# A change to a kernel

A Trainium2 kernel in raw Bass. Each change is traced through the code before it is run; then its result is given, and at the end why.

## The inputs

From the reference program:

~~~python
kernel_name = 'mk_gnn_resnorm_d1_gnn_r8_1375a5'
_drawn_inputs = setup_inputs
def setup_inputs(seed: int=0):
    np.random.seed(seed)
    _w = jnp.asarray
    def _rec_inputs():
        import jax
        import jax.numpy as jnp
        _gk = jax.random.key(seed)
        x = -0.000202 + 1 * jax.random.normal(jax.random.fold_in(_gk, 1), (6250, 128), jnp.float32)
        _s = jax.random.randint(jax.random.fold_in(_gk, 2), (50000,), 0, 6250, jnp.int32)
        _d = jax.random.randint(jax.random.fold_in(_gk, 3), (50000,), 0, 6250, jnp.int32)
        _loop = jnp.arange(6250, dtype=jnp.int32)
        src = jnp.concatenate([_s, _d, _loop])
        dst = jnp.concatenate([_d, _s, _loop])
        _o = jnp.argsort(dst, stable=True)
        src = src[_o]
        dst = dst[_o]
        edge_type_40 = jax.random.randint(jax.random.fold_in(_gk, 13), (106250,), 0, 40, jnp.int32)
        return (x, src, dst, edge_type_40)
    x, src, dst, edge_type_40 = _rec_inputs()
    def _L0_gnn_setup():
        import jax, jax.numpy as jnp
        import numpy as np
        N, E, D, R = (6250, 200000, 128, 40)
        DIFFUSION_STEPS = 1
        key = jax.random.key(seed)
        ks = jax.random.split(key, 8)
        return {'h': jax.random.normal(ks[0], (N, D), dtype=jnp.float32), 'rFeatures': jax.random.normal(ks[1], (R, D), dtype=jnp.float32), 'relation_weights': jax.random.normal(ks[2], (R, D, D), dtype=jnp.float32) * (1.0 / np.sqrt(D)), 'loop_weight': jax.random.normal(ks[3], (D, D), dtype=jnp.float32) * (1.0 / np.sqrt(D)), 'norm': jax.random.uniform(ks[4], (N, 1), dtype=jnp.float32), 'edge_src': jax.random.randint(ks[5], (E,), 0, N, dtype=jnp.int32), 'edge_dst': jax.random.randint(ks[6], (E,), 0, N, dtype=jnp.int32), 'edge_type': jax.random.randint(ks[7], (E,), 0, R, dtype=jnp.int32)}
    _L0_gnn_all = _L0_gnn_setup()
    _L0_gnn_in = {k: v for k, v in _L0_gnn_all.items() if k in ('rFeatures', 'relation_weights', 'loop_weight')}
    del _L0_gnn_all
    return {'x': x, 'src': src, 'dst': dst, 'edge_type_40': edge_type_40, 'L0_gnn_rFeatures': _L0_gnn_in['rFeatures'], 'L0_gnn_relation_weights': _L0_gnn_in['relation_weights'], 'L0_gnn_loop_weight': _L0_gnn_in['loop_weight']}
def setup_inputs(seed=0):
    import zlib
    import numpy as np
    out = dict(_drawn_inputs(seed))
    spreads = {}
    factors = {}
    for name, (base, spread) in spreads.items():
        noise = np.random.default_rng([zlib.crc32(name.encode()), seed]).standard_normal(out[name].shape)
        drawn = base * np.exp(spread * noise) if base else spread * noise
        out[name] = jnp.asarray(drawn.astype(out[name].dtype))
    for name, factor in factors.items():
        out[name] = (out[name] * factor).astype(out[name].dtype)
    return out
~~~

## The kernel

This version passes the check below. Parts that the changes do not touch are left out, as marked.

~~~python
from contextlib import ExitStack
import concourse.bass as bass
from concourse import mybir
ALU = mybir.AluOpType
AX = mybir.AxisListType
F32 = mybir.dt.float32
BF16 = mybir.dt.bfloat16
FP16 = mybir.dt.float16
I32 = mybir.dt.int32
F32R = mybir.dt.float32r
P = 128
N, E, D, R = 6250, 106250, 128, 40
EPS = 1e-05
BANK = 512
BLOCK = P
BLOCKS = -(-N // BLOCK)
LAST_ROWS = N - (BLOCKS - 1) * BLOCK
TPB = 17
TILES = BLOCKS * TPB
FULL = E // P
REST = E - FULL * P
assert TILES * P >= E
WIN = 12
COLS = R + 1
SEGS = 4
SEG = BLOCK + WIN
AHEAD = 5
COLS_T = TILES + TPB
POS = 20
POS_LOAD = 4
ROUND_SHIFT = 10
ROUND_MULT = -(-(1 << ROUND_SHIFT) // SEGS)
assert all(b * ROUND_MULT >> ROUND_SHIFT == b // SEGS for b in range(BLOCKS + 1))
HOTS = 9
HALF = 8
HALVES = [range(0, HALF), range(HALF, TPB)]
BANKS = 6
REUSE = 5
assert AHEAD >= REUSE
PAIR = 2
assert HALF % PAIR == 0
SAFE = 10
SUMS_FROM = 13
SUMS_LATE = 12
LAST_LATE = 8
LAST_SUMS_FROM = 11
LAST_SHARE = 3
FIN_LAST_AT = 10
FIN_AT, DEG_AT = 8, 16
LN_STEPS = 9
W_LOAD = 5
W_LOADS = R // W_LOAD + 1
CHECKS = 7
CLEARS = range(0, 1), range(1, 2)
USED = -(-E // P)
RAW = 2 * TPB
GROUPS = -(-TPB // 2)
HIGH_AHEAD = 4
LOW_AHEAD = 3
LAST = BLOCKS - 1
FREE_W = 25
PLAIN_BLOCKS = 5
PLAIN = PLAIN_BLOCKS * TPB
X_PARTS = 125
X_ROWS = N // X_PARTS
STAGE = 5
STAGES = X_ROWS // STAGE
assert X_PARTS * STAGE * STAGES == N
STAGE_AT = {0: (2, 5, 8, 11, 14), 1: (2, 5, 8, 11)}
STAGED_FIRST = 1
G_NODES = 448
G_CHUNKS = BLOCKS * BLOCK // G_NODES
G_RELS = 4
G_GROUPS = R // G_RELS
G_SETUP = 2
G_STEPS = 3 + R + 3 * G_CHUNKS
assert G_CHUNKS * G_NODES == BLOCKS * BLOCK and G_GROUPS * G_RELS == R
PARTS = 2
assert STAGED_FIRST + sum(len(v) for v in STAGE_AT.values()) == STAGES and PLAIN_BLOCKS >= 4
assert USED > LAST * TPB + SUMS_FROM and R % W_LOAD == 0 and FREE_W % W_LOAD == 0
def bank_of(k):
    return k % BANKS
assert all(bank_of(k) != bank_of(n % TPB) for k in range(TPB) for n in range(k + 1, k + REUSE))
def hot_of(k):
    return HOTS - 1 if k == TPB - 1 else k % (HOTS - 1)
def build(nc, x, src_main, src_rest, dst_main, dst_rest, type_main, type_rest, r_features, relation_w, loop_w, out):
    with ExitStack() as ctx:
        x_parts = nc.dram_tensor("x_parts", [N, PARTS * D], F32, kind="Internal").ap()
        def sb(name, shape, dt):
            return ctx.enter_context(nc.sbuf_tensor(name, shape, dt))
        def psum(name, shape, dt=F32):
            return ctx.enter_context(nc.psum_tensor(name, shape, dt))
        def sem(name):
            return ctx.enter_context(nc.semaphore(name))
        w = sb("w", [P, COLS, D], F32)
        loop = sb("loop", [P, D], F32)
        ident = sb("ident", [P, P], F32)
        ones = sb("ones", [P, P], F32)
# ... lines 99 to 106 left out
        def pieces(flat):
            at = 0
            while True:
                cols = yield (flat[:, at - cols:at] if at else None)
                at += cols
                assert at <= flat.shape[1]
        def pieces_in(flat):
            made = pieces(flat)
            next(made)
            return made.send
# ... lines 117 to 120 left out
        after = piece(TILES)
# ... lines 122 to 133 left out
        rows = sb("rows", [P, TPB, PARTS, D], F32R)
        x_in = sb("x_in", [X_PARTS, STAGE, D], F32)
        x_out = sb("x_out", [X_PARTS, 2, STAGE, PARTS, D], F32R)
        hot = sb("hot", [P, HOTS, R * WIN], F32R)
        hot_node = sb("hot_node", [P, TPB, WIN], BF16)
        hot_type = sb("hot_type", [P, TPB, P], BF16)
        cnt_last = sb("cnt_last", [P, LAST_ROWS], F32)
        agg_sb = sb("agg_sb", [P, BLOCK], F32)
        cnt_sb = sb("cnt_sb", [P, BLOCK], F32)
        deg = sb("deg", [P, 1], F32)
        deg_root = sb("deg_root", [P, 1], F32)
        var_eps = sb("var_eps", [P, 1], F32)
        var_root = sb("var_root", [P, 1], F32)
        norm = sb("norm", [P, 1], F32)
        h_sb = sb("h_sb", [P, D], F32)
        x_blk = sb("x_blk", [P, D], F32)
        y_sb = sb("y_sb", [P, D], F32)
        y_sum = sb("y_sum", [P, 1], F32)
        y_mid = sb("y_mid", [P, D], F32)
        rstd = sb("rstd", [P, 1], F32)
        out_sb = sb("out_sb", [P, D], F32)
        banks = [psum(f"win_ps{b}", [P, BANK]) for b in range(BANKS)]
        win_ps = [b[:, 0:COLS * WIN].rearrange("p (r n) -> p r n", n=WIN) for b in banks]
        agg_ps = psum("agg_ps", [P, BLOCK])
        fin_ps = psum("fin_ps", [P, D + 1])
        last_agg_ps = banks[3][:, 0:LAST_ROWS]
        last_fin_ps = banks[4][:, 0:D + 1]
        g_prod_ps = banks[5]
        g_turn_ps, g_agg_ps, g_cnt_ps = (
            banks[b][:, 0:n] for b, n in ((2, P), (3, G_NODES), (4, G_NODES)))
        broken_ps = fin_ps[0:1, 0:CHECKS]
        lo_ps = banks[0:2]
        edges_loaded = sem("edges_loaded")
        first_src_loaded = sem("first_src_loaded")
        src_loaded = sem("src_loaded")
        heads_loaded = sem("heads_loaded")
        w_loaded = sem("w_loaded")
# ... lines 171 to 200 left out
        hot_ready = sem("hot_ready")
        tile_done = sem("tile_done")
        copied = sem("copied")
        added = sem("added")
        merged = sem("merged")
        cleared = sem("cleared")
        sums_done = sem("sums_done")
        agg_ready = sem("agg_ready")
        fin_done = sem("fin_done")
        ln = sem("ln")
        rooted = sem("rooted")
        x_blk_loaded = sem("x_blk_loaded")
        stored = sem("stored")
        last_counted = sem("last_counted")
        def at_least(eng, s, v):
            if not isinstance(v, int) or v > 0:
                eng.wait_ge(s, v)
        def known(i, low):
            return not isinstance(i, int) or i >= low
        def known_less(i, high):
            return not isinstance(i, int) or i < high
        def seg_start(eng, block):
            if isinstance(block, int):
                return block % SEGS * SEG
            return eng.snap((block % SEGS) * SEG, min_val=0, max_val=(SEGS - 1) * SEG)
        def clear_ring(copy, segs):
            for s in segs:
                copy(ring[:, :, s * SEG:s * SEG + WIN], zeros[:])
                ins = copy(ring[:, :, s * SEG + BLOCK:(s + 1) * SEG], zeros[:])
            ins.then_inc(ring_zero, 1)
        def tiles_of(i):
            return min(TPB, USED - i * TPB) if isinstance(i, int) else TPB
        def group_of(t):
            return t // TPB * GROUPS + t % TPB // 2
        def pair_ahead(i, k, by):
            j = k // 2 + by
            return (i, j) if j < GROUPS else (i + 1, j - GROUPS)
        def stage_of(i, k):
            return STAGED_FIRST + sum(len(STAGE_AT[b]) for b in range(i)) + STAGE_AT[i].index(k)
        def pair_rows(i, j):
            n = min(2 * j + 2, tiles_of(i)) - 2 * j
            at = slice(2 * j, 2 * j + n)
            if isinstance(i, int):
                start = i % 2 * TPB + 2 * j
                return at, raw[:, start:start + n]
            start = (i % 2) * TPB + 2 * j
            return at, raw[:, bass.ds(start, n)]
        def window(eng, regs, i, k):
            if k % POS_LOAD == 0:
                n = min(POS_LOAD, TPB - k)
                at = i * POS + k
                eng.load(regs[k:k + n], pos[0:1, at:at + n] if isinstance(i, int) else pos[0:1, bass.ds(at, n)])
            return eng.snap(regs[k], min_val=0, max_val=SEGS * SEG - WIN)
        def path(eng, in_order, in_general):
            eng.wait_ge(path_known, 1)
            which = eng.alloc_register(f"path_{eng.engine.name}")
            eng.load(which, general[0:1, 0:1])
            with eng.If_eq(which, 0):
                in_order()
            with eng.Else():
                in_general()
        def g_tiles(tile):
            def loop_on(eng):
                tile(0)
                with eng.Fori(1, TILES) as t:
                    tile(t)
            return loop_on
        def column(t):
            return slice(t, t + 1) if isinstance(t, int) else bass.ds(t, 1)
        def nodes(c):
            return slice(c * BLOCK, (c + 1) * BLOCK) if isinstance(c, int) else bass.ds(c * BLOCK, BLOCK)
        def g_finish(eng, step):
            step(3, False, False, False, True)
            with eng.Fori(4, BLOCKS + 1) as i:
                step(i, False, False, False, True)
            for i in range(BLOCKS + 1, BLOCKS + 3):
                step(i, False, False, False, True)
# ... lines 278 to 290 left out
            def stage_load(n):
                sp.dma_start(x_in[:], x_v[:, n * STAGE:(n + 1) * STAGE]).then_inc(stage_loaded, 16)
# ... lines 293 to 306 left out
            def in_order():
                for n in range(STAGES):
                    sp.wait_ge(stage_low, n + 1)
                    if n + 1 < STAGES:
                        stage_load(n + 1)
                    sp.dma_start(parts_v[:, n * STAGE:(n + 1) * STAGE], x_out[:, n % 2].bitcast(F32)).then_inc(
                        staged[n % 2], 16)
            def g_load(t):
                if not isinstance(t, int):
                    sp.wait_ge(g_step, t * G_STEPS + G_SETUP)
                sp.dma_start(g_src[:], src[:, column(t)]).then_inc(g_idx, 16)
            path(sp, in_order, lambda: g_tiles(g_load)(sp))
        @block.gpsimd
        def _(pool):
# ... lines 321 to 333 left out
            def gather(t):
# ... lines 335 to 338 left out
                if t >= PLAIN:
                    if t == PLAIN:
                        for h in range(2):
                            pool.wait_ge(staged[h], len(range(h, STAGES, 2)) * 16)
                    pool.wait_ge(tile_done, t - TPB + 1)
                    pool.indirect_dma_start(
# ... lines 345 to 354 left out
            def in_order():
                pool.wait_ge(src_loaded, 2 * 16)
                for t in range(TPB, USED):
                    gather(t)
            def g_gather():
                pool.indirect_dma_start(g_rows, None, x, bass.IndirectOffsetOnAxis(ap=g_src[:], axis=0)).then_inc(
                    g_gathered, 16)
            def in_general():
                for k in range(TPB):
                    pool.wait_ge(gathered[k], 16)
                pool.wait_ge(g_step, G_SETUP)
                pool.wait_ge(g_idx, 16)
                g_gather()
                want, then = (pool.alloc_register(f"g_want{n}") for n in range(2))
                pool.reg_mov(then, 2 * 16)
                with pool.Fori(1, TILES):
                    pool.reg_mov(want, then)
                    pool.wait_ge(g_idx, want)
                    pool.reg_add(then, want, 16)
                    g_gather()
            path(pool, in_order, in_general)
        @block.scalar
        def _(act):
# ... lines 378 to 387 left out
            def stage_high_part(n):
                act.wait_ge(stage_loaded, (n + 1) * 16)
                if n >= 2:
                    act.wait_ge(staged[n % 2], n // 2 * 16)
                nc.scalar.copy(x_out[:, n % 2, :, 0], x_in[:]).then_inc(stage_high, 1)
            def high(i, j):
                at, whole = pair_rows(i, j)
                for k in range(at.start, at.stop):
                    act.wait_ge(gathered[k], (i + 1) * 16)
                nc.scalar.copy(rows[:, at, 0], whole).then_inc(high_done, 1)
            regs = [act.alloc_register(f"act_pos{k}") for k in range(TPB)]
            def step(i, tiles, sums, late, fin):
                if tiles and isinstance(i, int):
                    act.wait_ge(pos_ready, 16)
                for k in range(TPB):
                    if tiles and k < tiles_of(i):
                        t = i * TPB + k
                        if k % 2 == 0:
                            ahead, j = pair_ahead(i, k, HIGH_AHEAD)
                            if isinstance(ahead, int) and ahead < PLAIN_BLOCKS:
                                high(ahead, j)
                        if k == 0:
                            if isinstance(i, int) and i == 0:
                                act.wait_ge(ring_zero, len(CLEARS))
                            if known(i, 1):
                                act.wait_ge(cleared, i)
                        if isinstance(i, int) and k in STAGE_AT.get(i, ()):
                            stage_high_part(stage_of(i, k))
                        start = window(act, regs, i, k)
                        act.wait_ge(tile_done, t + 1)
                        at_least(act, copied, t)
                        nc.scalar.copy(ring[:, :, bass.ds(start + 1, WIN - 1)],
                                       win_ps[bank_of(k)][:, :, 1:WIN]).then_inc(copied, 1)
                    if late and k == 8:
                        c = i - 2
                        if known(i, 3):
                            act.wait_ge(merged, i - 2)
                        at_least(act, fin_done, c)
                        if not tiles or not known(i, 3):
                            act.wait_ge(copied, min(i * TPB, USED))
                            act.wait_ge(added, min(i * TPB, USED))
                        s = seg_start(act, c)
                        nc.scalar.copy(cnt_sb[:], ring[:, R, bass.ds(s, BLOCK)] if not isinstance(s, int) else
                                       ring[:, R, s:s + BLOCK]).then_inc(agg_ready, 1)
                    if late and k == (SUMS_LATE - 1 if known_less(i, LAST) else LAST_LATE):
                        act.wait_ge(sums_done, i - 1)
                        nc.scalar.copy(agg_sb[:], agg_ps[:]).then_inc(agg_ready, 1)
                    if fin:
                        c = i - 3
                        if k == 5:
                            act.wait_ge(ln, c * LN_STEPS + 1)
                            nc.scalar.sqrt(deg_root[:], deg[:]).then_inc(rooted, 1)
                        if k == 10 and known_less(i, BLOCKS + 2):
                            act.wait_ge(ln, c * LN_STEPS + 4)
                            nxt = x[(c + 1) * P:min((c + 2) * P, N), :] if isinstance(c, int) else x[
                                bass.ds((c + 1) * P, P), :]
                            act.dma_start(x_blk[0:nxt.shape[0], :], nxt).then_inc(x_blk_loaded, 16)
                        if k == 12:
                            act.wait_ge(ln, c * LN_STEPS + 7)
                            nc.scalar.sqrt(var_root[:], var_eps[:]).then_inc(rooted, 1)
                        if k == 16:
                            act.wait_ge(ln, (c + 1) * LN_STEPS)
                            to = out[c * P:min((c + 1) * P, N), :] if isinstance(c, int) else out[bass.ds(c * P, P), :]
                            act.dma_start(to, out_sb[0:to.shape[0], :]).then_inc(stored, 16)
            def g_turn(t):
                act.wait_ge(g_turned, t + 1)
                nc.scalar.copy(g_rows_t, g_turn_ps).then_inc(g_copied, 1)
            def g_finish_step(i, tiles, sums, late, fin):
                c = i - 3
                act.wait_ge(g_step, G_SETUP + TILES * G_STEPS)
                at_least(act, fin_done, c)
                nc.scalar.copy(cnt_sb[:], g_cnt[:, nodes(c)]).then_inc(agg_ready, 1)
                act.wait_ge(sums_done, c + 1)
                nc.scalar.copy(agg_sb[:], agg_ps[:]).then_inc(agg_ready, 1)
                step(i, tiles, sums, late, fin)
            def in_general():
                g_tiles(g_turn)(act)
                g_finish(act, g_finish_step)
            def root_of_degree(c):
                act.wait_ge(ln, c * LN_STEPS + 1)
                nc.scalar.sqrt(deg_root[:], deg[:]).then_inc(rooted, 1)
            def next_x(c):
                n = min(P, N - (c + 1) * P)
                act.wait_ge(ln, c * LN_STEPS + 4)
                act.dma_start(x_blk[0:n, :], x[(c + 1) * P:(c + 1) * P + n, :]).then_inc(x_blk_loaded, 16)
            def root_and_store(c):
                n = min(P, N - c * P)
                act.wait_ge(ln, c * LN_STEPS + 7)
                nc.scalar.sqrt(var_root[:], var_eps[:]).then_inc(rooted, 1)
                act.wait_ge(ln, (c + 1) * LN_STEPS)
                act.dma_start(out[c * P:c * P + n, :], out_sb[0:n, :]).then_inc(stored, 16)
            def drain():
                s = seg_start(act, LAST - 1)
                act.wait_ge(merged, LAST - 1)
                act.wait_ge(fin_done, LAST - 1)
                nc.scalar.copy(cnt_sb[:], ring[:, R, s:s + BLOCK]).then_inc(agg_ready, 1)
                root_of_degree(LAST - 2)
                act.wait_ge(merged, LAST)
                s = seg_start(act, LAST)
                nc.scalar.copy(cnt_last[:], ring[:, R, s:s + LAST_ROWS]).then_inc(agg_ready, 1)
                next_x(LAST - 2)
                root_and_store(LAST - 2)
                act.wait_ge(sums_done, LAST)
                nc.scalar.copy(agg_sb[:], agg_ps[:]).then_inc(agg_ready, 1)
                root_of_degree(LAST - 1)
                next_x(LAST - 1)
                root_and_store(LAST - 1)
                root_of_degree(LAST)
                act.wait_ge(sums_done, LAST + 1)
                nc.scalar.copy(agg_sb[:, 0:LAST_ROWS], last_agg_ps).then_inc(agg_ready, 1)
                root_and_store(LAST)
            def in_order():
                for n in range(STAGED_FIRST):
                    stage_high_part(n)
                for j in range(HIGH_AHEAD):
                    high(0, j)
                run(act, step)
                drain()
# ... lines 506 to 508 left out
        def _(dve):
            done = [0]
            def chain(ins):
                done[0] += 1
                ins.then_inc(meta, 1)
                dve.wait_ge(meta, done[0])
            nc.vector.memset(zeros[:], 0.0).then_inc(zeros_done, 1)
            nc.vector.memset(hot_type[:, :, R:], 0.0).then_inc(types_padded, 1)
            dve.wait_ge(iota_done, 1)
            nc.vector.tensor_copy(iota[:], iota_i)
# ... lines 519 to 549 left out
            for n, (op, limit) in enumerate(((ALU.is_lt, 0), (ALU.is_gt, 0), (ALU.is_gt, WIN - 1), (ALU.is_gt, WIN - 1),
                                             (ALU.is_gt, 1), (ALU.is_lt, -1), (ALU.is_lt, 0))):
                ins = nc.vector.tensor_scalar(broken[:, n:n + 1], worst[:, n:n + 1], float(limit), None, op)
            ins.then_inc(broken_done, 1)
            dve.wait_ge(broken_summed, 1)
            chain(nc.vector.reduce_sum(broken_sum[:], broken_ps, AX.X))
# ... lines 556 to 560 left out
            nc.vector.scalar_tensor_tensor(out=pos_2d[:, tiles], in0=rounds[:, tiles], scalar=-float(SEGS * SEG),
                                           in1=head_off[:, tiles], op0=ALU.mult, op1=ALU.add).then_inc(pos_done, 1)
            dve.wait_ge(const_done, 2)
            dve.wait_ge(loop_loaded, 16)
            nc.vector.tensor_tensor(loop[:], loop[:], ident[:], ALU.add).then_inc(loop_done, 1)
            regs = [dve.alloc_register(f"dve_pos{k}") for k in range(TPB)]
            def stage_low_part(n):
                dve.wait_ge(stage_high, n + 1)
                nc.vector.tensor_tensor(x_out[:, n % 2, :, 1], x_in[:], x_out[:, n % 2, :, 0].bitcast(F32),
                                        ALU.subtract).then_inc(stage_low, 1)
            def low(i, j):
                at, whole = pair_rows(i, j)
                dve.wait_ge(high_done, i * GROUPS + j + 1)
                nc.vector.tensor_tensor(rows[:, at, 1], whole, rows[:, at, 0].bitcast(F32), ALU.subtract).then_inc(low_done, 1)
            def one_hot(t, buffer):
                nc.vector.tensor_scalar(hot[:, buffer], iota[:], key_f[:, column(t)], None, ALU.is_equal).then_inc(
                    hot_ready, 1)
            def one_hot_types(i, h):
                ks, t = HALVES[h], i * TPB + HALVES[h][0]
                n = len(ks)
                ts = slice(t, t + n) if isinstance(t, int) else bass.ds(t, n)
                at = slice(ks[0], ks[0] + n)
                nc.vector.tensor_tensor(
                    hot_node[:, at], iota[:, 0:WIN].unsqueeze(1).to_broadcast([P, n, WIN]),
                    rel_f[:, ts].unsqueeze(2).to_broadcast([P, n, WIN]), ALU.is_equal)
                nc.vector.tensor_tensor(
                    hot_type[:, at, 0:R], iota[:, 0:R].unsqueeze(1).to_broadcast([P, n, R]),
                    typ_f[:, ts].unsqueeze(2).to_broadcast([P, n, R]), ALU.is_equal).then_inc(types_ready, 1)
            def finish(c, k, ps=fin_ps, n=P):
                if k == 3:
                    if ps is fin_ps:
                        dve.wait_ge(fin_done, c + 1)
                    else:
                        dve.wait_ge(last_counted, 1)
                    nc.vector.tensor_scalar(deg[0:n], ps[0:n, D:D + 1], 1.0, None, ALU.max).then_inc(ln, 1)
                if k == 6:
                    dve.wait_ge(rooted, 2 * c + 1)
                    nc.vector.reciprocal(norm[:], deg_root[:]).then_inc(ln, 1)
                if k == 7:
                    dve.wait_ge(ln, c * LN_STEPS + 2)
                    if ps is not fin_ps:
                        dve.wait_ge(fin_done, c + 1)
                    nc.vector.tensor_scalar(h_sb[0:n], ps[0:n, 0:D], norm[0:n], 0.0, ALU.mult, ALU.max).then_inc(ln, 1)
                if k == 8:
                    dve.wait_ge(ln, c * LN_STEPS + 3)
                    dve.wait_ge(x_blk_loaded, (c + 1) * 16)
                    nc.vector.tensor_tensor(y_sb[:], h_sb[:], x_blk[:], ALU.add).then_inc(ln, 1)
                if k == 9:
                    dve.wait_ge(ln, c * LN_STEPS + 4)
                    nc.vector.reduce_sum(y_sum[:], y_sb[:], AX.X).then_inc(ln, 1)
                if k == 10:
                    dve.wait_ge(ln, c * LN_STEPS + 5)
                    nc.vector.tensor_scalar(y_mid[:], y_sb[:], float(D), y_sum[:], ALU.mult, ALU.subtract).then_inc(ln, 1)
                if k == 11:
                    dve.wait_ge(ln, c * LN_STEPS + 6)
                    nc.vector.tensor_tensor_reduce(out=h_sb[:], in0=y_mid[:], in1=y_mid[:], scale=1.0 / D ** 3, scalar=EPS,
                                                   op0=ALU.mult, op1=ALU.add, accum_out=var_eps[:]).then_inc(ln, 1)
                if k == 13:
                    dve.wait_ge(rooted, 2 * c + 2)
                    nc.vector.reciprocal(rstd[:], var_root[:]).then_inc(ln, 1)
                if k == 14:
                    dve.wait_ge(ln, c * LN_STEPS + 8)
                    at_least(dve, stored, c * 16)
                    nc.vector.tensor_scalar(out_sb[:], y_mid[:], rstd[:], 1.0 / D, ALU.mult, ALU.mult).then_inc(ln, 1)
            def merge(i, tiles):
                dve.wait_ge(added, i * TPB + SAFE if tiles else USED)
                if not tiles:
                    dve.wait_ge(copied, USED)
                head, tail = seg_start(dve, i - 1), seg_start(dve, i - 2)
                nc.vector.tensor_tensor(
                    ring[:, :, bass.ds(head, WIN)], ring[:, :, bass.ds(head, WIN)],
                    ring[:, :, bass.ds(tail + BLOCK, WIN)], ALU.add).then_inc(merged, 1)
            def clear(i):
                if known(i, 2):
                    dve.wait_ge(merged, i - 1)
                    dve.wait_ge(sums_done, i - 1)
                    dve.wait_ge(agg_ready, 2 * (i - 2) + 1)
                old = seg_start(dve, i - 2)
                nc.vector.tensor_copy(ring[:, :, bass.ds(old, WIN)], zeros[:])
                nc.vector.tensor_copy(ring[:, :, bass.ds(old + BLOCK, WIN)], zeros[:]).then_inc(cleared, 1)
            def step(i, tiles, sums, late, fin):
                c = i - 3
                for k in range(TPB):
                    if sums and known(i, 2) and k == SAFE:
                        merge(i, tiles)
                    if tiles and k < tiles_of(i):
                        t = i * TPB + k
                        if k % 2 == 0:
                            ahead, j = pair_ahead(i, k, LOW_AHEAD)
                            if isinstance(ahead, int) and ahead < PLAIN_BLOCKS:
                                low(ahead, j)
                        if k == 4:
                            one_hot_types(i, 1)
                        if k == 14 and known_less(i, LAST):
                            clear(i)
                        if k == 13 and known_less(i, LAST):
                            one_hot_types(i + 1, 0)
                        if known_less(t + AHEAD, USED):
                            one_hot(t + AHEAD, hot_of((k + AHEAD) % TPB))
                        if isinstance(i, int) and k in STAGE_AT.get(i, ()):
                            stage_low_part(stage_of(i, k))
                        start = window(dve, regs, i, k)
                        dve.wait_ge(copied, t + 1)
                        at_least(dve, added, t)
                        if k == 0 and known(i, 1):
                            dve.wait_ge(cleared, i)
                        a = ring[:, :, bass.ds(start, 1)]
                        nc.vector.tensor_tensor(a, a, win_ps[bank_of(k)][:, :, 0:1], ALU.add).then_inc(added, 1)
                    if fin:
                        finish(c, k)
            def drain():
                merge(LAST + 1, False)
                for c in range(LAST - 2, LAST):
                    for k in range(TPB):
                        finish(c, k)
                for k in range(TPB):
                    finish(LAST, k, last_fin_ps, LAST_ROWS)
            def in_order():
                one_hot_types(0, 0)
                for t in range(AHEAD):
                    one_hot(t, hot_of(t))
                for n in range(STAGED_FIRST):
                    stage_low_part(n)
                for j in range(LOW_AHEAD):
                    low(0, j)
                dve.wait_ge(pos_ready, 16)
                dve.wait_ge(ring_zero, len(CLEARS))
                run(dve, step)
                drain()
            def g_tile(t):
                n = [t * G_STEPS + G_SETUP]
                def then(ins):
                    n[0] = n[0] + 1
                    ins.then_inc(g_step, 1)
                    dve.wait_ge(g_step, n[0])
                then(nc.vector.tensor_scalar(g_mask, iota[:, 0:R], typ_f[:, column(t)], None, ALU.is_equal))
# ... lines 697 to 714 left out
            def in_general():
                dve.wait_ge(stage_loaded, 16)
                dve.wait_ge(pos_ready, 16)
                dve.wait_ge(ring_zero, len(CLEARS))
                nc.vector.memset(g_agg, 0.0).then_inc(g_step, 1)
                nc.vector.memset(g_cnt, 0.0).then_inc(g_step, 1)
                dve.wait_ge(g_step, G_SETUP)
                g_tiles(g_tile)(dve)
                g_finish(dve, step)
            path(dve, in_order, in_general)
        @block.tensor
        def _(pe):
# ... lines 727 to 729 left out
            for b in range(2):
                ins = nc.tensor.matmul(lo_ps[b][:, 0:half], ones[0:1, :], dst_f[0:1, b * half:(b + 1) * half],
                                       start=True, stop=True)
            ins.then_inc(lo_spread, 1)
            pe.wait_ge(broken_done, 1)
            nc.tensor.matmul(broken_ps, ones[:, 0:1], broken[:], start=True, stop=True).then_inc(broken_summed, 1)
            pe.wait_ge(types_padded, 1)
            def tile(i, k):
                t = i * TPB + k
                if k % PAIR == 0:
                    if k in (0, HALF):
                        pe.wait_ge(types_ready, 2 * i + 1 + k // HALF)
                    pair = range(k, min(k + PAIR, tiles_of(i)))
                    last = i * TPB + pair[-1]
                    if known(last, REUSE):
                        pe.wait_ge(added, last - REUSE + 1)
                    else:
                        pe.wait_ge(hot_ready, last + 1)
                    for n in pair:
                        nc.tensor.matmul(banks[bank_of(n)][:, R * WIN:COLS * WIN], hot_type[:, n], hot_node[:, n],
                                         start=True, stop=True)
                if not known_less(i, PLAIN_BLOCKS) or not isinstance(i, int):
                    pe.wait_ge(gathered[k], (i + 1) * 16)
                elif k % 2 == 0:
                    pe.wait_ge(low_done, i * GROUPS + k // 2 + 1)
                for part in range(PARTS):
                    ins = nc.tensor.matmul(banks[bank_of(k)][:, 0:R * WIN], rows[:, k, part, :], hot[:, hot_of(k)],
                                           start=False, stop=(part == PARTS - 1), skip_group_check=True)
                ins.then_inc(tile_done, 1)
            slots = TPB - SUMS_FROM + SUMS_LATE
            late_from = COLS * (TPB - SUMS_FROM) // slots
            def relations(rs, seg):
                for r in rs:
                    ins = nc.tensor.matmul(agg_ps[:], w[:, r, :], ring[:, r, bass.ds(seg, BLOCK)], start=(r == 0),
                                           stop=(r == COLS - 1))
                if COLS - 1 in rs:
                    ins.then_inc(sums_done, 1)
            def slot(n):
                return range(COLS * n // slots, COLS * (n + 1) // slots)
            def late_slot(n):
                left = COLS - late_from
                return range(late_from + left * n // LAST_LATE, late_from + left * (n + 1) // LAST_LATE)
            def finish_sums(c):
                pe.wait_ge(agg_ready, 2 * (c + 1))
                at_least(pe, ln, (c - 1) * LN_STEPS + 3)
                if isinstance(c, int) and c == 0:
                    pe.wait_ge(loop_done, 1)
                nc.tensor.matmul(fin_ps[:, D:D + 1], cnt_sb[:], ones[:, 0:1], start=True, stop=True)
                nc.tensor.matmul(fin_ps[:, 0:D], agg_sb[:], loop[:], start=True, stop=True).then_inc(fin_done, 1)
            def step(i, tiles, sums, late, fin):
                if late:
                    last_seg = seg_start(pe, i - 2)
                if sums:
                    seg = seg_start(pe, i - 1)
                for k in range(TPB):
                    if tiles and k < tiles_of(i):
                        tile(i, k)
                    if fin and k == 2:
                        finish_sums(i - 3)
                    if known_less(i, LAST):
                        if late and k < SUMS_LATE:
                            relations(slot(TPB - SUMS_FROM + k), last_seg)
                        if sums and k == SUMS_FROM:
                            sums_from(i)
                        if sums and k >= SUMS_FROM:
                            relations(slot(k - SUMS_FROM), seg)
                    elif tiles:
                        if k < LAST_LATE:
                            relations(late_slot(k), last_seg)
                        if k == FIN_LAST_AT:
                            finish_sums(i - 2)
                        if k == LAST_SUMS_FROM:
                            sums_from(i)
                        if LAST_SUMS_FROM <= k < tiles_of(i):
                            at = (k - LAST_SUMS_FROM) * LAST_SHARE
                            relations(range(at, at + LAST_SHARE), seg)
            def sums_from(i):
                if known(i, 2):
                    pe.wait_ge(merged, i - 1)
                else:
                    pe.wait_ge(added, i * TPB + SAFE)
                    pe.wait_ge(w_loaded, W_LOADS * 16)
                at_least(pe, agg_ready, 2 * (i - 1))
            def drain():
                done = (tiles_of(LAST) - LAST_SUMS_FROM) * LAST_SHARE
                relations(range(done, COLS), seg_start(pe, LAST - 1))
                seg = seg_start(pe, LAST)
                pe.wait_ge(merged, LAST)
                for r in range(COLS):
                    if r == FIN_AT:
                        pe.wait_ge(agg_ready, 2 * LAST + 1)
                        finish_sums(LAST - 1)
                    if r == DEG_AT:
                        nc.tensor.matmul(last_fin_ps[0:LAST_ROWS, D:D + 1], cnt_last[:], ones[:, 0:1], start=True,
                                         stop=True).then_inc(last_counted, 1)
                    ins = nc.tensor.matmul(last_agg_ps, w[:, r, :], ring[:, r, seg:seg + LAST_ROWS], start=(r == 0),
                                           stop=(r == COLS - 1))
                ins.then_inc(sums_done, 1)
                pe.wait_ge(agg_ready, 2 * LAST + 2)
                nc.tensor.matmul(last_fin_ps[0:LAST_ROWS, 0:D], agg_sb[:, 0:LAST_ROWS], loop[:], start=True,
                                 stop=True).then_inc(fin_done, 1)
            def g_tile(t):
                pe.wait_ge(g_gathered, (t + 1) * 16)
                nc.tensor.transpose(g_turn_ps, g_rows, ident[:]).then_inc(g_turned, 1)
                pe.wait_ge(g_copied, t + 1)
                for j in range(G_GROUPS):
                    at_least(pe, g_step, t * G_STEPS + G_SETUP + 3 + j * G_RELS)
                    nc.tensor.matmul(g_prod_ps[:], g_rows_t,
                                     w[:, j * G_RELS:(j + 1) * G_RELS, :].rearrange("p r f -> p (r f)"),
                                     start=True, stop=True).then_inc(g_products, 1)
                for q in range(G_CHUNKS):
                    pe.wait_ge(g_step, t * G_STEPS + G_SETUP + 3 + R + 3 * q + 1)
                    nc.tensor.matmul(g_agg_ps, g_msg, g_hot, start=True, stop=True)
                    nc.tensor.matmul(g_cnt_ps, g_type, g_hot, start=True, stop=True).then_inc(g_parts, 1)
            def g_finish_step(i, tiles, sums, late, fin):
                c = i - 3
                pe.wait_ge(g_step, G_SETUP + TILES * G_STEPS)
                at_least(pe, agg_ready, 2 * c)
                nc.tensor.matmul(agg_ps[:], w[:, R, :], g_cnt[:, nodes(c)], start=True, stop=False)
                nc.tensor.matmul(agg_ps[:], ident[:], g_agg[:, nodes(c)], start=False, stop=True).then_inc(sums_done, 1)
                step(i, tiles, sums, late, fin)
            def in_general():
                pe.wait_ge(w_loaded, W_LOADS * 16)
                g_tiles(g_tile)(pe)
                g_finish(pe, g_finish_step)
            def in_order():
                run(pe, step)
                drain()
            path(pe, in_order, in_general)
def run(eng, step):
    for i in range(BLOCKS):
        step(i, True, i >= 1, i >= 2, i >= 3)
_OUT = (N, D)
def kernel(x, src, dst, edge_type_40, L0_gnn_rFeatures, L0_gnn_relation_weights, L0_gnn_loop_weight):
# ... lines 864 to 875 left out
    args = [nc.dram_tensor(k, a.shape, mybir.dt.from_np(a.dtype), kind="ExternalInput").ap() for k, a in arrays.items()]
    out = nc.dram_tensor("out", _OUT, F32, kind="ExternalOutput").ap()
# ... lines 878 to 881 left out
~~~

## The check

Each version is built for the chip and then run in the instruction-level simulator with its race detector on. The run must end, and the outputs must be finite and agree with the reference within bounds. A version can fail by a data race, a semaphore race, a deadlock, NaN or inf, wrong values, a read of memory that it has not written, or a refusal by the build. The simulator fills memory that was never written with NaN and refuses most reads of bytes that still belong to an earlier tile.

## Change 1, to the kernel above

~~~diff
--- before.py
+++ after.py
@@ -24,19 +24,18 @@
 COLS = R + 1
 SEGS = 4
 SEG = BLOCK + WIN
-AHEAD = 5
+AHEAD = 7
 COLS_T = TILES + TPB
 POS = 20
 POS_LOAD = 4
 ROUND_SHIFT = 10
 ROUND_MULT = -(-(1 << ROUND_SHIFT) // SEGS)
 assert all(b * ROUND_MULT >> ROUND_SHIFT == b // SEGS for b in range(BLOCKS + 1))
-HOTS = 9
+HOTS = 8
 HALF = 8
 HALVES = [range(0, HALF), range(HALF, TPB)]
-BANKS = 6
-REUSE = 5
-assert AHEAD >= REUSE
+BANKS = 7
+assert AHEAD >= BANKS and HOTS > AHEAD
 PAIR = 2
 assert HALF % PAIR == 0
 SAFE = 10
@@ -45,7 +44,7 @@
 LAST_LATE = 8
 LAST_SUMS_FROM = 11
 LAST_SHARE = 3
-FIN_LAST_AT = 10
+FIN_TILE, FIN_LAST_TILE = 3, 11
 FIN_AT, DEG_AT = 8, 16
 LN_STEPS = 9
 W_LOAD = 5
@@ -78,11 +77,21 @@
 PARTS = 2
 assert STAGED_FIRST + sum(len(v) for v in STAGE_AT.values()) == STAGES and PLAIN_BLOCKS >= 4
 assert USED > LAST * TPB + SUMS_FROM and R % W_LOAD == 0 and FREE_W % W_LOAD == 0
-def bank_of(k):
-    return k % BANKS
-assert all(bank_of(k) != bank_of(n % TPB) for k in range(TPB) for n in range(k + 1, k + REUSE))
-def hot_of(k):
-    return HOTS - 1 if k == TPB - 1 else k % (HOTS - 1)
+def bank_users():
+    users = []
+    for t in range(USED):
+        i, k = divmod(t, TPB)
+        users.append(("tile", t))
+        if k == FIN_TILE and i >= 3:
+            users.append(("fin", i - 3))
+        if k == FIN_LAST_TILE and i == LAST:
+            users.append(("fin", LAST - 2))
+    return users + [("fin", LAST - 1)]
+USERS = bank_users()
+BANK_OF = {user: n % BANKS for n, user in enumerate(USERS)}
+LAST_USER = {user: USERS[n - BANKS] for n, user in enumerate(USERS) if n >= BANKS}
+def bank_of(t):
+    return BANK_OF["tile", t]
 def build(nc, x, src_main, src_rest, dst_main, dst_rest, type_main, type_rest, r_features, relation_w, loop_w, out):
     with ExitStack() as ctx:
         x_parts = nc.dram_tensor("x_parts", [N, PARTS * D], F32, kind="Internal").ap()
@@ -145,6 +154,7 @@
         var_eps = sb("var_eps", [P, 1], F32)
         var_root = sb("var_root", [P, 1], F32)
         norm = sb("norm", [P, 1], F32)
+        fin_sb = sb("fin_sb", [P, D + 1], F32)
         h_sb = sb("h_sb", [P, D], F32)
         x_blk = sb("x_blk", [P, D], F32)
         y_sb = sb("y_sb", [P, D], F32)
@@ -154,14 +164,17 @@
         out_sb = sb("out_sb", [P, D], F32)
         banks = [psum(f"win_ps{b}", [P, BANK]) for b in range(BANKS)]
         win_ps = [b[:, 0:COLS * WIN].rearrange("p (r n) -> p r n", n=WIN) for b in banks]
+        def fin_ps(c):
+            return banks[BANK_OF["fin", c]][:, 0:D + 1]
         agg_ps = psum("agg_ps", [P, BLOCK])
-        fin_ps = psum("fin_ps", [P, D + 1])
-        last_agg_ps = banks[3][:, 0:LAST_ROWS]
-        last_fin_ps = banks[4][:, 0:D + 1]
+        free_banks = [b for b in range(BANKS) if b != BANK_OF["fin", LAST - 1]]
+        last_agg_ps = banks[free_banks[0]][:, 0:LAST_ROWS]
+        last_fin_ps = banks[free_banks[1]][:, 0:D + 1]
         g_prod_ps = banks[5]
         g_turn_ps, g_agg_ps, g_cnt_ps = (
             banks[b][:, 0:n] for b, n in ((2, P), (3, G_NODES), (4, G_NODES)))
-        broken_ps = fin_ps[0:1, 0:CHECKS]
+        g_fin_ps = banks[6][:, 0:D + 1]
+        broken_ps = banks[2][0:1, 0:CHECKS]
         lo_ps = banks[0:2]
         edges_loaded = sem("edges_loaded")
         first_src_loaded = sem("first_src_loaded")
@@ -207,6 +220,7 @@
         sums_done = sem("sums_done")
         agg_ready = sem("agg_ready")
         fin_done = sem("fin_done")
+        fin_copied = sem("fin_copied")
         ln = sem("ln")
         rooted = sem("rooted")
         x_blk_loaded = sem("x_blk_loaded")
@@ -417,7 +431,11 @@
                         act.wait_ge(tile_done, t + 1)
                         at_least(act, copied, t)
                         nc.scalar.copy(ring[:, :, bass.ds(start + 1, WIN - 1)],
-                                       win_ps[bank_of(k)][:, :, 1:WIN]).then_inc(copied, 1)
+                                       win_ps[bank_of(t)][:, :, 1:WIN]).then_inc(copied, 1)
+                    if fin and tiles and k == FIN_TILE:
+                        copy_fin(i - 3, fin_ps(i - 3))
+                    if fin and tiles and not known_less(i, LAST) and k == FIN_LAST_TILE:
+                        copy_fin(LAST - 2, fin_ps(LAST - 2))
                     if late and k == 8:
                         c = i - 2
                         if known(i, 3):
@@ -449,6 +467,10 @@
                             act.wait_ge(ln, (c + 1) * LN_STEPS)
                             to = out[c * P:min((c + 1) * P, N), :] if isinstance(c, int) else out[bass.ds(c * P, P), :]
                             act.dma_start(to, out_sb[0:to.shape[0], :]).then_inc(stored, 16)
+            def copy_fin(c, ps):
+                act.wait_ge(fin_done, c + 1)
+                at_least(act, ln, (c - 1) * LN_STEPS + 3)
+                nc.scalar.copy(fin_sb[:], ps).then_inc(fin_copied, 1)
             def g_turn(t):
                 act.wait_ge(g_turned, t + 1)
                 nc.scalar.copy(g_rows_t, g_turn_ps).then_inc(g_copied, 1)
@@ -459,6 +481,7 @@
                 nc.scalar.copy(cnt_sb[:], g_cnt[:, nodes(c)]).then_inc(agg_ready, 1)
                 act.wait_ge(sums_done, c + 1)
                 nc.scalar.copy(agg_sb[:], agg_ps[:]).then_inc(agg_ready, 1)
+                copy_fin(c, g_fin_ps)
                 step(i, tiles, sums, late, fin)
             def in_general():
                 g_tiles(g_turn)(act)
@@ -489,6 +512,7 @@
                 root_and_store(LAST - 2)
                 act.wait_ge(sums_done, LAST)
                 nc.scalar.copy(agg_sb[:], agg_ps[:]).then_inc(agg_ready, 1)
+                copy_fin(LAST - 1, fin_ps(LAST - 1))
                 root_of_degree(LAST - 1)
                 next_x(LAST - 1)
                 root_and_store(LAST - 1)
@@ -586,10 +610,10 @@
                 nc.vector.tensor_tensor(
                     hot_type[:, at, 0:R], iota[:, 0:R].unsqueeze(1).to_broadcast([P, n, R]),
                     typ_f[:, ts].unsqueeze(2).to_broadcast([P, n, R]), ALU.is_equal).then_inc(types_ready, 1)
-            def finish(c, k, ps=fin_ps, n=P):
-                if k == 3:
-                    if ps is fin_ps:
-                        dve.wait_ge(fin_done, c + 1)
+            def finish(c, k, ps=fin_sb, n=P):
+                if k == 4:
+                    if ps is fin_sb:
+                        dve.wait_ge(fin_copied, c + 1)
                     else:
                         dve.wait_ge(last_counted, 1)
                     nc.vector.tensor_scalar(deg[0:n], ps[0:n, D:D + 1], 1.0, None, ALU.max).then_inc(ln, 1)
@@ -598,7 +622,7 @@
                     nc.vector.reciprocal(norm[:], deg_root[:]).then_inc(ln, 1)
                 if k == 7:
                     dve.wait_ge(ln, c * LN_STEPS + 2)
-                    if ps is not fin_ps:
+                    if ps is not fin_sb:
                         dve.wait_ge(fin_done, c + 1)
                     nc.vector.tensor_scalar(h_sb[0:n], ps[0:n, 0:D], norm[0:n], 0.0, ALU.mult, ALU.max).then_inc(ln, 1)
                 if k == 8:
@@ -656,7 +680,7 @@
                         if k == 13 and known_less(i, LAST):
                             one_hot_types(i + 1, 0)
                         if known_less(t + AHEAD, USED):
-                            one_hot(t + AHEAD, hot_of((k + AHEAD) % TPB))
+                            one_hot(t + AHEAD, (t + AHEAD) % HOTS)
                         if isinstance(i, int) and k in STAGE_AT.get(i, ()):
                             stage_low_part(stage_of(i, k))
                         start = window(dve, regs, i, k)
@@ -665,7 +689,7 @@
                         if k == 0 and known(i, 1):
                             dve.wait_ge(cleared, i)
                         a = ring[:, :, bass.ds(start, 1)]
-                        nc.vector.tensor_tensor(a, a, win_ps[bank_of(k)][:, :, 0:1], ALU.add).then_inc(added, 1)
+                        nc.vector.tensor_tensor(a, a, win_ps[bank_of(t)][:, :, 0:1], ALU.add).then_inc(added, 1)
                     if fin:
                         finish(c, k)
             def drain():
@@ -678,7 +702,7 @@
             def in_order():
                 one_hot_types(0, 0)
                 for t in range(AHEAD):
-                    one_hot(t, hot_of(t))
+                    one_hot(t, t % HOTS)
                 for n in range(STAGED_FIRST):
                     stage_low_part(n)
                 for j in range(LOW_AHEAD):
@@ -739,21 +763,24 @@
                 if k % PAIR == 0:
                     if k in (0, HALF):
                         pe.wait_ge(types_ready, 2 * i + 1 + k // HALF)
-                    pair = range(k, min(k + PAIR, tiles_of(i)))
-                    last = i * TPB + pair[-1]
-                    if known(last, REUSE):
-                        pe.wait_ge(added, last - REUSE + 1)
+                    pair = range(t, i * TPB + min(k + PAIR, tiles_of(i)))
+                    before = [LAST_USER["tile", n] for n in pair if ("tile", n) in LAST_USER]
+                    if len(before) == len(pair):
+                        pe.wait_ge(added, max(n + 1 for kind, n in before if kind == "tile"))
                     else:
-                        pe.wait_ge(hot_ready, last + 1)
+                        pe.wait_ge(hot_ready, pair[-1] + 1)
+                    for kind, c in before:
+                        if kind == "fin":
+                            pe.wait_ge(fin_copied, c + 1)
                     for n in pair:
-                        nc.tensor.matmul(banks[bank_of(n)][:, R * WIN:COLS * WIN], hot_type[:, n], hot_node[:, n],
-                                         start=True, stop=True)
+                        nc.tensor.matmul(banks[bank_of(n)][:, R * WIN:COLS * WIN], hot_type[:, n % TPB],
+                                         hot_node[:, n % TPB], start=True, stop=True)
                 if not known_less(i, PLAIN_BLOCKS) or not isinstance(i, int):
                     pe.wait_ge(gathered[k], (i + 1) * 16)
                 elif k % 2 == 0:
                     pe.wait_ge(low_done, i * GROUPS + k // 2 + 1)
                 for part in range(PARTS):
-                    ins = nc.tensor.matmul(banks[bank_of(k)][:, 0:R * WIN], rows[:, k, part, :], hot[:, hot_of(k)],
+                    ins = nc.tensor.matmul(banks[bank_of(t)][:, 0:R * WIN], rows[:, k, part, :], hot[:, t % HOTS],
                                            start=False, stop=(part == PARTS - 1), skip_group_check=True)
                 ins.then_inc(tile_done, 1)
             slots = TPB - SUMS_FROM + SUMS_LATE
@@ -769,13 +796,18 @@
             def late_slot(n):
                 left = COLS - late_from
                 return range(late_from + left * n // LAST_LATE, late_from + left * (n + 1) // LAST_LATE)
-            def finish_sums(c):
+            def finish_sums(c, ps):
                 pe.wait_ge(agg_ready, 2 * (c + 1))
-                at_least(pe, ln, (c - 1) * LN_STEPS + 3)
+                if ps is g_fin_ps:
+                    at_least(pe, fin_copied, c)
+                else:
+                    kind, n = LAST_USER["fin", c]
+                    assert kind == "tile"
+                    pe.wait_ge(added, n + 1)
                 if isinstance(c, int) and c == 0:
                     pe.wait_ge(loop_done, 1)
-                nc.tensor.matmul(fin_ps[:, D:D + 1], cnt_sb[:], ones[:, 0:1], start=True, stop=True)
-                nc.tensor.matmul(fin_ps[:, 0:D], agg_sb[:], loop[:], start=True, stop=True).then_inc(fin_done, 1)
+                nc.tensor.matmul(ps[:, D:D + 1], cnt_sb[:], ones[:, 0:1], start=True, stop=True)
+                nc.tensor.matmul(ps[:, 0:D], agg_sb[:], loop[:], start=True, stop=True).then_inc(fin_done, 1)
             def step(i, tiles, sums, late, fin):
                 if late:
                     last_seg = seg_start(pe, i - 2)
@@ -784,8 +816,8 @@
                 for k in range(TPB):
                     if tiles and k < tiles_of(i):
                         tile(i, k)
-                    if fin and k == 2:
-                        finish_sums(i - 3)
+                    if fin and k == FIN_TILE:
+                        finish_sums(i - 3, fin_ps(i - 3) if tiles else g_fin_ps)
                     if known_less(i, LAST):
                         if late and k < SUMS_LATE:
                             relations(slot(TPB - SUMS_FROM + k), last_seg)
@@ -796,8 +828,8 @@
                     elif tiles:
                         if k < LAST_LATE:
                             relations(late_slot(k), last_seg)
-                        if k == FIN_LAST_AT:
-                            finish_sums(i - 2)
+                        if k == FIN_LAST_TILE:
+                            finish_sums(i - 2, fin_ps(i - 2))
                         if k == LAST_SUMS_FROM:
                             sums_from(i)
                         if LAST_SUMS_FROM <= k < tiles_of(i):
@@ -818,7 +850,7 @@
                 for r in range(COLS):
                     if r == FIN_AT:
                         pe.wait_ge(agg_ready, 2 * LAST + 1)
-                        finish_sums(LAST - 1)
+                        finish_sums(LAST - 1, fin_ps(LAST - 1))
                     if r == DEG_AT:
                         nc.tensor.matmul(last_fin_ps[0:LAST_ROWS, D:D + 1], cnt_last[:], ones[:, 0:1], start=True,
                                          stop=True).then_inc(last_counted, 1)
~~~

### Trace

1. Hunks in order.
- Constants: AHEAD 5→7, HOTS 9→8, BANKS 6→7; REUSE dropped; FIN_LAST_AT becomes FIN_TILE=3 and FIN_LAST_TILE=11.
- `bank_of(k)`/`hot_of` become a users list, with BANK_OF and LAST_USER, over tiles and "fin" uses.
- New SBUF `fin_sb`; `fin_ps` becomes a slice of a rotating bank; `last_*` banks chosen from `free_banks`; `broken_ps` moves to bank 2; `g_fin_ps` is bank 6.
- New semaphore `fin_copied`.
- ACT: bank index by t; `copy_fin` in `step`, `g_finish_step` and `drain`.
- DVE: `finish` reads `fin_sb`, with its first stage at k=4; hot index is t % HOTS.
- PE: waits for bank reuse come from LAST_USER; `finish_sums(c, ps)`; its call moves from k=2 to k=3.

2. PSUM space. There are seven `win_ps` tensors plus `agg_ps`, which is 8 banks of 2 KiB. The separate `fin_ps` is gone, so the total fits exactly. `fin_sb` adds 129×4 = 516 bytes per partition, which is small.

3. Counts. BLOCKS = 49 and LAST = 48. USED = ceil(106250/128) = 831, so the last block has 831−816 = 15 tiles. Can LAST_USER of a "fin" be a "fin"? For k=3, seven users back are tiles 3,2,1,0 of the block and 16,15,14 of the previous one, so it is tile 14. For LAST−2 (after k=11) it is k=5. For LAST−1 (after k=14), counting 14,13,12,fin,11,10,9, it is k=9. `assert kind == "tile"` holds each time.

4. Can `max(...)` in the PE wait be empty? A fin after k=3 is the last user of tile k=10 only, whose pair is (10, 11), and tile 11's last user is a tile. The lone tile 16, and lone tile 14 of the last block (last user k=8), have tiles. No build error there.

5. Hot buffers. At step t DVE writes buffer (t+7)%8 = (t−1)%8, last read by tile t−1. DVE has already passed `dve.wait_ge(copied, t + 1)` for t−1, and that copy waited `tile_done`. The write is ordered after the read.

6. Does the steady wait on `added` imply the hot exists? Pair (t, t+1) without fins waits for the add of tile t+1−7 = t−6, and hot t+1 is made at DVE step t−6, ahead of that add in the strict FIFO queue. With a fin as last user of tile 10, tile 11's last user is tile 5 and hot 11 is made at step 4. Both are covered.

7. The start of the rotation, by hand. Blocks 0 to 2 have no fins, so user n is tile n, with banks 0..6 for tiles 0..6 and bank 0 again for tile 7. LAST_USER exists from n = 7: tile 7 → tile 0.
- Pairs (0,1), (2,3), (4,5): `before` is empty, so the `else` branch waits `hot_ready` for 2, 4, 6. In the rotation these banks have no earlier user.
- Pair (6,7): `before = [("tile", 0)]`, length 1, while the pair has length 2. `if len(before) == len(pair)` is false, so the PE executes `pe.wait_ge(hot_ready, pair[-1] + 1)`, which is hot_ready ≥ 8. The following loop waits only for `kind == "fin"`. No wait on `added` ≥ 1 is issued.
- The PE then issues, for n=7, a start=True matmul into `banks[0][:, 480:492]`.

8. Does hot_ready ≥ 8 stand in for added ≥ 1? DVE's `in_order` makes hots 0..6, count 7. At step t=0 it runs `low(0,3)`, then `one_hot(7)`, raising hot_ready to 8, and only afterwards `dve.wait_ge(copied, 1)` and the add of tile 0 from `win_ps[0]`. So the count of 8 arrives before DVE's read of bank 0, and nothing in it depends on ACT's copy of tile 0.

9. Could another wait order it? Before the tile-7 matmul the PE has passed types_ready ≥ 1 at k=0 and low_done ≥ 1, 2, 3 at k=0, 2, 4; the wait for low_done ≥ 4 at k=6 comes after the pair loop. `low(0,0..2)` are issued before `run`. `high(0,0..3)` on ACT also precede `run`, so high_done ≥ 4 says nothing of ACT's first ring copy. On the PE, `tile_done` orders only the PE's own earlier writes before ACT. In the removed code, pair (4,5) gave `known(5, 5)` and waited added ≥ 1, closing the same reuse; that wait has gone for the first reuse.

10. Overlap. ACT's copy reads `win_ps[0][:, :, 1:WIN]`, whose row r=40 is columns 481..491; DVE reads column 480. The PE writes 480..491. The same bytes are written and read with no order. The Trainium skill's PSUM page also says that engines on one bank and quadrant must be kept apart by semaphore, since the chip does not arbitrate. From pair (8,9) on both members have last users, so added ≥ 3 is waited for; this hole is at tile 7 only. The skipped wait is certain on every schedule that takes the in-order path.

11. The remaining places. `finish_sums(c)` waits for `added` of its bank's last tile; DVE's add itself waited for `copied`, so both readers are done. Tile 10 waits `fin_copied`, raised by ACT right after tile 3's copy: no cycle. `copy_fin` waits ln ≥ (c−1)·9+3, met in the previous block at k=7, so `fin_sb` is free. DVE's k=4 wait on `fin_copied` needs ACT past k=3, while ACT's k=5 wait on `ln` needs DVE's k=4: progress.

12. Last block and drain. PE at k=11 needs agg_ready 96, from ACT's k=8 copies. In the drain, `copy_fin(LAST - 1)` follows the copy of `agg_sb` that PE's `finish_sums` waits for. The `free_banks` writes follow merged ≥ 48, which DVE raises only after `added` and `copied` reach USED. These close.

13. General path. `g_fin_ps` in bank 6 waits `fin_copied` ≥ c, and ACT's `copy_fin` precedes its `step`. The middle of DVE's `g_tile` is left out and is not needed here.

14. Weighing. Allocation, deadlock and indexing close. One fault remains: the mixed pair (6,7), where one tile has a last user and the other has none, drops the reuse wait for bank 0. The race detector should meet it within the first eight tiles, before any wrong value can reach an output. The forecast is a data race on PSUM bank 0 between the PE's tile-7 matmul and the reads of tile 0 by ACT and DVE.

Verdict before the run: it fails with a data race (chance of passing: 4 in 100).

### Result

The version failed with a data race.

~~~text
PsumBankConflict: PSUM bank conflict (core 0): PE WRITE(win_ps0) and the earlier Activation READ(win_ps0) both use PSUM bank 0, partitions 0-31, and nothing orders them: the earlier instruction is Activation instruction #15 and engine PE is only synchronized with Activation instructions through #13.
Prior Instruction I-4335 : ACT TensorCopy out=[dt.float32@ring_set:R[Activation_tmp_4340][[22960, 128], [560, 41], [1, 11]]] in=[dt.float32@win_ps0_set+1:[[512, 128], [12, 41], [1, 11]]]  update:S[copied]++1
Current Instruction I-25920 :  PE Matmult out=[dt.float32@win_ps0_set+480:[[512, 128], [1, 12]]] in=[dt.bfloat16@hot_node_set+84:[[204, 128], [1, 12]], dt.bfloat16@hot_type_set+896:[[2176, 128], [1, 128]]] start_tensor_calc=True stop_tensor_calc=True tile_size=(128, 128) tile_position=(0, 0) 
~~~

## Trying a fix

Step 7 found this: pair (6, 7) is mixed, so the PE waits only for hot_ready ≥ 8. I-25920 is tile 7's matmul at `win_ps0_set+480` (`hot_node_set+84` is 7·12), and I-4335 is ACT's tile 0 copy. The pair needs added ≥ 1.

~~~diff
--- before.py
+++ after.py
@@ -766,5 +766,5 @@
                     pair = range(t, i * TPB + min(k + PAIR, tiles_of(i)))
                     before = [LAST_USER["tile", n] for n in pair if ("tile", n) in LAST_USER]
-                    if len(before) == len(pair):
+                    if before:
                         pe.wait_ge(added, max(n + 1 for kind, n in before if kind == "tile"))
                     else:
~~~

Pair (6, 7) now waits for added ≥ 1. DVE issues that add after `copied` ≥ 1, so both readers of bank 0 are finished. Hot 7 precedes the same add in DVE's queue, so dropping hot_ready loses nothing. Tile 0's add needs no later PE work, hence no cycle. No nonempty `before` holds only fins, so `max` has an argument. The remaining risk is a later fault that this early stop hid, in the last block or the drain. Chance of passing: 86 in 100.

The patched version passed the check.

The pass bears out the cause and the forecast: pair (6, 7) waits for `added` ≥ 1, and nothing hidden appeared in the last block or the drain on the simulated in-order path; the version was not run on a chip. This cures the fault. Tile 6's count matmul, in an unused bank, now waits for tile 0's add too. The general path remains traced only, and the middle of DVE's `g_tile` on it is not printed.

## Why change 1 failed

The rule that decides is the one on the skill's PSUM page: two engines on one bank and quadrant must be ordered by a semaphore. `hot_ready` ≥ 8 orders the PE after the making of hot 7, which DVE does before its add of tile 0, so it does not order the PE after either read of bank 0.

Before the change `known(last, REUSE)` chose the wait by tile number, and REUSE was below BANKS, so every pair with a reused bank waited for `added`.

A chip would be exposed too: the PSUM page says it does not arbitrate, raises a collision error, and colliding reads mostly get wrong data.

The trace in hindsight. Steps 7 to 10 decided it: the mixed pair, the count of 8 reached too early, and the overlap from column 480 on.

Step 11 has one slip: "met in the previous block at k=7" is false for the fin of `LAST - 2`, whose ln count (c−1)·9+3 is reached by DVE at k=7 of the last block itself; that still precedes k=11, so the conclusion stands. It is also false for the fin of `LAST - 1`, whose count DVE reaches only in its drain; ACT's `root_and_store(LAST - 2)` has waited for a later `ln` count before that `copy_fin`, so nothing breaks.

Step 6 misnames a last user: counting back 10, 9, 8, 7, 6, 5, 4, tile 11's last user is tile 4, not tile 5. Hot 11 is made at DVE's step 4, ahead of the add of tile 4, so the pair is still covered.

Step 12 has a wrong count: at k=11 of the last block PE needs agg_ready 94, not 96, since `2 * (c + 1)` with c = 46 and `2 * (i - 1)` with i = 48 both give 94. ACT's k=8 copies of that block reach 94, so there is no deadlock there; 96 would come only from ACT's drain.

The first result settles the doubt of step 9: PE was synchronized with ACT only through #13, short of the copy at #15. It settles nothing of steps 11 and 12; the patched version's pass bears on those in the simulator only.

To carry over. When per-tile reuse waits are merged over a group, work the first group in which only some members have an earlier user: check that a branch for "not all have one" does not drop the wait of the member that does.
